# A change to a kernel

A Trainium2 kernel in raw Bass. Each change is traced through the code before it is run; then its result is given, and at the end why.

## The inputs

From the reference program:

~~~python
kernel_name = 'mk_xattn_seq_d4_seqx_r8_53e653'
~~~

The reference program's inputs, by name, type and shape:

~~~text
x: float32 [32, 64, 256]
ctx_2048: float32 [32, 64, 256]
mask_Bx1xSxS2_ff0: float32 [32, 1, 64, 64]
mask_BxS2_ik0: int32 [32, 64]
L0_xattn_Wn: float32 [64, 64]
L0_xattn_bn: float32 [64]
L0_xattn_Wm: float32 [64, 64]
L0_xattn_bm: float32 [64]
L0_xattn_Wl: float32 [64, 64]
L0_xattn_bl: float32 [64]
L0_xattn_Wo: float32 [64, 64]
L0_xattn_bo: float32 [64]
L1_xattn_ln1_scale: float32 [256]
L1_xattn_ln1_offset: float32 [256]
L1_xattn_wq1: float32 [256, 2048]
L1_xattn_bq1: float32 [2048]
L1_xattn_wk1: float32 [256, 2048]
L1_xattn_bk1: float32 [2048]
L1_xattn_wv1: float32 [256, 2048]
L1_xattn_bv1: float32 [2048]
L1_xattn_wo1: float32 [2048, 256]
L1_xattn_bo1: float32 [256]
L1_xattn_bias_k1: float32 [1, 1, 16, 128]
L1_xattn_bias_v1: float32 [1, 1, 16, 128]
L1_xattn_ln2_scale: float32 [256]
L1_xattn_ln2_offset: float32 [256]
L1_xattn_wq2: float32 [256, 2048]
L1_xattn_bq2: float32 [2048]
L1_xattn_wk2: float32 [256, 2048]
L1_xattn_bk2: float32 [2048]
L1_xattn_wv2: float32 [256, 2048]
L1_xattn_bv2: float32 [2048]
L1_xattn_wo2: float32 [2048, 256]
L1_xattn_bo2: float32 [256]
L1_xattn_bias_k2: float32 [1, 1, 16, 128]
L1_xattn_bias_v2: float32 [1, 1, 16, 128]
L1_xattn_ln_mlp_scale: float32 [256]
L1_xattn_ln_mlp_offset: float32 [256]
L1_xattn_w_fc1: float32 [256, 1024]
L1_xattn_b_fc1: float32 [1024]
L1_xattn_w_fc2: float32 [1024, 256]
L1_xattn_b_fc2: float32 [256]
L2_xattn_Wq: float32 [256, 256]
L2_xattn_bq: float32 [256]
L2_xattn_Wk: float32 [256, 64]
L2_xattn_bk: float32 [64]
L2_xattn_Wv: float32 [256, 64]
L2_xattn_bv: float32 [64]
L2_xattn_Wo: float32 [256, 256]
L2_xattn_bo: float32 [256]
L2_xattn_gamma: float32 [256]
L2_xattn_beta: float32 [256]
L3_xattn_q_w: float32 [256, 256]
L3_xattn_q_b: float32 [256]
L3_xattn_kv_w: float32 [256, 512]
L3_xattn_kv_b: float32 [512]
L3_xattn_out_w: float32 [256, 256]
L3_xattn_out_b: float32 [256]
L3_xattn_postnorm_w: float32 [256]
L3_xattn_mlp_w1: float32 [256, 1024]
L3_xattn_mlp_b1: float32 [1024]
L3_xattn_mlp_w2: float32 [1024, 256]
L3_xattn_mlp_b2: float32 [256]
~~~

## The kernel

This version passes the check below. Parts that the changes do not touch are left out, as marked.

~~~python
import concourse.bass as bass
from concourse import mybir
from contextlib import ExitStack
import numpy as np
F32 = mybir.dt.float32
F32R = mybir.dt.float32r
I32 = mybir.dt.int32
ALU = mybir.AluOpType
ACT = mybir.ActivationFunctionType
X_AXIS = mybir.AxisListType.X
B, T, D = 32, 64, 256
P = 128
PAIRS = B * T // P
KT = D // P
TOK = B * T
BLK = 512
NBLK = TOK // BLK
PPB = BLK // P
H1, K1 = 16, 128
HG = 4
# ... lines 21 to 23 left out
BANK, PSUM_BANKS = 512, 8
ds = bass.ds
class Mem:
    def __init__(self, nc, tag, psum=None):
        self.nc, self.tag, self.psum, self.stack, self.banks, self.sems = nc, tag, psum, ExitStack(), 0, []
# ... lines 29 to 38 left out
    def sb(self, name, shape, dt=F32):
        return self.stack.enter_context(self.nc.sbuf_tensor(f"{self.tag}_{name}", shape, dt))
    def ps(self, name, shape=(P, 512)):
        size, at = int(np.prod(shape[1:])), self.banks * BANK
        self.banks += -(-size // BANK)
        assert self.banks <= PSUM_BANKS, name
        view = self.psum[0:shape[0], at:at + size]
        dims = " ".join(f"d{n}" for n in range(len(shape) - 1))
        sizes = {f"d{n}": s for n, s in enumerate(shape[1:])}
        return view.rearrange(f"p ({dims}) -> p {dims}", **sizes) if len(shape) > 2 else view
    def sem(self, name):
        self.sems.append(self.stack.enter_context(self.nc.semaphore(f"{self.tag}_{name}")))
        return self.sems[-1]
# ... lines 52 to 58 left out
def load(nc, sp, loads, arrived):
    if not loads:
        return
    with nc.allow_non_contiguous_dma(reason="biases of interleaved keys and values: 512 words"):
        for dst, src in loads:
            sp.dma_start(dst, src).then_inc(arrived, 16)
    sp.wait_ge(arrived, 16 * len(loads))
# ... lines 66 to 73 left out
        rows = m.sb("rows", [5 * H1, 2, P])
# ... lines 75 to 77 left out
        cols_ps = m.ps("cols_ps", (P, 2, 5 * H1))
# ... lines 79 to 86 left out
        rows_in, cols_psum = m.sem("rows_in"), m.sem("cols_psum")
# ... lines 88 to 111 left out
            def _(pool):
                pool.memset(G.ident[:, :], 0.0).then_inc(ident_zero, 1)
                pool.wait_ge(ident_zero, 1)
                pool.affine_select(out=G.ident[:, :], in_=G.ident[:, :], compare_op=ALU.not_equal, fill=1.0,
                                   base=0, pattern=[[-1, P]], channel_multiplier=1).then_inc(ident_made, 1)
                pool.memset(G.minus_half[:, :], -0.5).then_inc(half_made, 1)
                pool.wait_ge(half_made, 1)
                for t in range(2):
                    for half in range(2):
                        ps = slice(half * PAIRS // 2, (half + 1) * PAIRS // 2)
                        pool.wait_ge(mv_done[t], ps.stop)
                        pool.tensor_scalar(rstd[t][:, ps], mv[t][:, ps, 1], 1e-5, None, ALU.add).then_inc(eps_added[t], 1)
                        pool.wait_ge(eps_added[t], half + 1)
                        pool.tensor_tensor(rstd[t][:, ps], rstd[t][:, ps], G.minus_half[:, 0:PAIRS // 2], ALU.pow).then_inc(rstd_done[t], 1)
# ... lines 126 to 147 left out
            def _(act):
                for p in range(PAIRS):
                    act.wait_ge(transposed, p + 1)
                    act.activation(G.ctx_hi[:, :, p * P:(p + 1) * P], ctx_psum[p % 3][:, :, :], ACT.Copy).then_inc(hi_done, 1)
                act.wait_ge(shift_done, 1)
                for p in range(PAIRS):
                    act.activation(G.xn[:, PAIRS + p, :], G.ctx_tok[:, p, :], ACT.Identity,
                                   bias=shift[:, p:p + 1], scale=rstd[0][:, p:p + 1])
# ... lines 156 to 195 left out
        prob = [m.sb(f"prob{i}", [P, 2, 2, D]) for i in range(2)]
# ... lines 197 to 200 left out
        rsum = m.sb("rsum", [P, 4])
        mix_ps = m.ps("mix_ps", (P, 2, D))
        y_ps = m.ps("y_ps", (P, 2, P))
        s_ps = [m.ps(f"s_ps{i}", (P, 2, D)) for i in range(2)]
        t_ps = [m.ps(f"t_ps{i}", (P, 2, D)) for i in range(2)]
        o_ps = m.ps("o_ps", (P, D))
        c_fixed, mix_psum, mix_done, s_psum = (m.sem(n) for n in ("c_fixed", "mix_psum", "mix_done", "s_psum"))
        max_done, exp_done, rsum_done, prob_done = (m.sem(n) for n in ("max_done", "exp_done", "rsum_done", "prob_done"))
        t_psum, t_act, t_dve = (m.sem(n) for n in ("t_psum", "t_act", "t_dve"))
        y_psum, y_done, o_psum, x_done = (m.sem(n) for n in ("y_psum", "y_done", "o_psum", "x_done"))
# ... lines 211 to 213 left out
            def _(pool):
                def body(j, front, back):
                    for q in range(2):
                        if front:
                            u = 2 * j + q
                            if back:
                                pool.wait_ge(y_psum, u - 1)
                            pool.tensor_copy(c_fix[q][:, :], G.ctx_tok[:, ds(u, 1), :]).then_inc(c_fixed, 1)
                body(0, True, False)
                with pool.Fori(1, STEPS) as j:
                    body(j, True, True)
# ... lines 225 to 335 left out
def phase_features(nc, G, tag, src, dst_hi, dst_lo, kind, eps=0.0, scale=None, offset=None,
                   update=False, mlp=None, loads=(), have_stats=True,
                   attention=None):
# ... lines 339 to 355 left out
        arrived = m.sem("arrived")
        if attention:
            i_att, wo_dram, bo_dram = attention
            wo, bo = m.sb("wo", [P, H1, D]), m.sb("bo", [1, D])
# ... lines 360 to 494 left out
                def normalize(b):
                    dve.wait_ge(rstd_done, b + 1)
                    dve.wait_ge(mv_done, PPB * (b + 1))
                    for p in range(PPB * b, PPB * (b + 1)):
                        if kind == "ln":
                            dve.tensor_scalar(normed[:, p, :], src[:, p, :], mv[:, p, 0:1], rstd[:, p:p + 1],
                                              ALU.subtract, ALU.mult).then_inc(normed_done, 1)
                        else:
                            dve.tensor_scalar(normed[:, p, :], src[:, p, :], rstd[:, p:p + 1], None,
                                              ALU.mult).then_inc(normed_done, 1)
# ... lines 505 to 539 left out
    w.loads = [(w.stage_qk[:, h, n, :, :], w.qk_dram[n][:, :, h * K1:(h + 1) * K1]) for h in range(2) for n in range(2)] + \
              [(w.stage_vo[:, :].rearrange("p (k n) -> p k n", k=KT), w.v_dram[:, :, 0:HG * K1])]
    return w
def phase_layer1_attention(nc, A, G, i, w):
    NI = NG * NBLK
    KP = T + 1
    CHUNKS = HG * PPB
    GROUPS = ((0, 6), (6, 12), (12, 16))
    stage_qk, stage_vo = w.stage_qk, w.stage_vo
    q_scale = float(K1) ** -0.5
    with Mem(nc, f"att{i}", G.psum) as m:
        q_sb = m.sb("q_sb", [P, HG, BLK])
        k_sb = m.sb("k_sb", [P, HG, 2 * PPB, KP])
        v_sb = m.sb("v_sb", [P, PPB, HG * K1])
        pt = m.sb("pt", [P, HG, 2, 2, 2, T])
# ... lines 555 to 558 left out
        soft = m.sb("soft", [P, CHUNKS, KP])
        prob = m.sb("prob", [P, CHUNKS, T])
        rmax, rsum, rinv = (m.sb(n, [P, CHUNKS]) for n in ("rmax", "rsum", "rinv"))
        bp_t = m.sb("bp_t", [P, 2, 2, 2, T])
        q_ps, k_ps = m.ps("q_ps"), m.ps("k_ps")
        s_ps = [m.ps(f"s_ps{n}", (P, b - a, KP)) for n, (a, b) in enumerate(GROUPS)]
        t_ps = [m.ps(f"t_ps{n}", (P, 2, 2, P)) for n in range(2)]
        o_full = m.ps("o_ps")
        v_ps = [q_ps, k_ps]
        flat = [t[:, :, :, :].rearrange("p h a n -> p (h a n)") for t in t_ps]
        c_ps = [q_ps, k_ps, flat[0], flat[1]]
        o_ps = [o_full[:, 0:D], flat[1][:, 0:D]]
# ... lines 571 to 575 left out
        q_psum, k_psum, v_psum, s_psum, t_psum, c_psum, o_psum, bt_psum = (m.sem(n) for n in
            ("q_psum", "k_psum", "v_psum", "s_psum", "t_psum", "c_psum", "o_psum", "bt_psum"))
# ... lines 578 to 580 left out
        max_done, shifted, exp_done, sum_done, inv_done, prob_ready = (m.sem(n) for n in
            ("max_done", "shifted", "exp_done", "sum_done", "inv_done", "prob_ready"))
# ... lines 583 to 585 left out
        with nc.Block() as block:
            @block.sync
            def _(sp):
                for g in range(NG):
                    for h in range(2 if g == 0 else 0, HG):
                        sp.wait_ge(wqk_ready, HG * g + h - 1)
                        for n in range(2):
                            head = HG * g + h
                            sp.dma_start(stage_qk[:, h % 2, n, :, :],
                                         w.qk_dram[n][:, :, head * K1:(head + 1) * K1]).then_inc(qk_in[h % 2], 16)
                    if g:
                        sp.wait_ge(wo_ready, g)
                        sp.dma_start(stage_vo[:, :].rearrange("p (k n) -> p k n", k=KT),
                                     w.v_dram[:, :, HG * K1 * g:HG * K1 * (g + 1)]).then_inc(vo_in, 16)
                    sp.wait_ge(wv_ready, g + 1)
                    sp.dma_start(stage_vo[:, :].rearrange("p (h n) -> p h n", h=HG),
                                 w.o_dram[:, HG * g:HG * (g + 1), :]).then_inc(vo_in, 16)
# ... lines 603 to 641 left out
                def scores(j):
                    pe.wait_ge(kb_ready, j // NBLK + 1)
                    if j:
                        pe.wait_ge(shifted, len(GROUPS) * j)
                    for n in range(CHUNKS):
                        h, c = divmod(n, PPB)
                        if c == 0:
                            pe.wait_ge(q_ready, HG * j + h + 1)
                            pe.wait_ge(k_ready, HG * j + h + 1)
                        pp, u = divmod(c, 2)
                        group = n // 6
                        for r in range(2):
                            batch = 4 * pp + 2 * r + u
                            mm = pe.matmul(s_ps[group][T * r:T * r + T, n % 6, :], q_sb[:, h, batch * T:(batch + 1) * T],
                                           k_sb[:, h, batch, :], start=True, stop=True)
                        if n + 1 == GROUPS[group][1]:
                            mm.then_inc(s_psum, 1)
                def turn(j, pair):
                    pe.wait_ge(prob_ready, len(GROUPS) * j + pair + 2)
                    if j:
                        pe.wait_ge(ot_ready, HG * j)
                        pe.wait_ge(x_added, PPB * j)
                    for h in range(2):
                        for pp in range(2):
                            n = PPB * (2 * pair + h) + 2 * pp
                            mm = pe.transpose(t_ps[pair][:, h, pp, :], prob[:, n:n + 2, :].rearrange("p c t -> p (c t)"), G.ident[:, :])
                    mm.then_inc(t_psum, 1)
# ... lines 669 to 705 left out
                def context(j):
                    for copied in v_ready:
                        pe.wait_ge(copied, 2 * j + 2)
                    pe.wait_ge(q_ready, HG * min(j + 2, NI))
                    pe.wait_ge(k_ready, HG * min(j + 2, NI))
                    for h in range(HG):
                        pe.wait_ge(pt_ready, 4 * j + 2 * (h // 2) + 2 if h < 2 else 4 * j + 4)
                        for p in range(PPB):
                            mm = pe.matmul(c_ps[h][:, p * P:(p + 1) * P], v_sb[:, p, h * K1:(h + 1) * K1],
                                           pt[:, h, p // 2, p % 2, :, :].rearrange("p u t -> p (u t)"), start=True, stop=True)
                        mm.then_inc(c_psum, 1)
# ... lines 717 to 755 left out
            def _(act):
                def exponent(j, group):
                    a, b = GROUPS[group]
                    act.wait_ge(shifted, len(GROUPS) * j + group + 1)
                    act.activation(soft[:, a:b, :], soft[:, a:b, :], ACT.Exp, scale=q_scale).then_inc(exp_done, 1)
# ... lines 761 to 767 left out
                for j in range(NI + 2):
# ... lines 769 to 783 left out
                    for h in range(HG):
                        if j < NI:
# ... lines 786 to 790 left out
                            act.activation(k_sb[:, h, :, 0:T], k_ps[:, :].rearrange("p (b t) -> p b t", t=T), ACT.Identity,
                                           bias=G.cols[:, i - 1, H1 + head:H1 + head + 1]).then_inc(k_ready, 1)
                        for pair in range(2 if h == 2 and 1 <= j <= NI else 0):
                            act.wait_ge(t_psum, 2 * (j - 1) + pair + 1)
                            for u in range(2):
                                half = slice(T * u, T * u + T)
# ... lines 797 to 800 left out
            def _(dve):
# ... lines 802 to 817 left out
                def normalize(j, group):
                    a, b = GROUPS[group]
                    done = len(GROUPS) * j + group + 1
                    dve.wait_ge(exp_done, done)
                    dve.tensor_reduce(rsum[:, a:b], soft[:, a:b, :], X_AXIS, ALU.add).then_inc(sum_done, 1)
                    dve.wait_ge(sum_done, done)
                    dve.reciprocal(rinv[:, a:b], rsum[:, a:b]).then_inc(inv_done, 1)
                    dve.wait_ge(inv_done, done)
                    if j:
                        dve.wait_ge(t_psum, 2 * j)
                    dve.tensor_tensor(prob[:, a:b, :], soft[:, a:b, 0:T],
                                      rinv[:, a:b].unsqueeze(2).to_broadcast([P, b - a, T]), ALU.mult).then_inc(prob_ready, 1)
# ... lines 830 to 840 left out
                def add_output(j, p):
                    pair = PPB * (j % NBLK) + p
                    dve.wait_ge(o_psum, PPB * j + p + 1)
                    dve.tensor_tensor(G.x_res[:, pair, :], o_ps[p % 2], G.x_res[:, pair, :], ALU.add).then_inc(x_added, 1)
                    if last_group(j):
                        dve.wait_ge(x_added, PPB * j + p + 1)
                        dve.bn_stats(G.stats[:, pair, :], G.x_res[:, pair, :])
# ... lines 848 to 885 left out
def phase_mlp(nc, G, tag, feat_hi, feat_lo, w, func, join_context=False, loads=()):
    LAG, RING = 2, 4
    with Mem(nc, tag, G.psum) as m:
# ... lines 889 to 895 left out
        arrived, b1_psum, b1_done, b2_added = (m.sem(n) for n in ("arrived", "b1_psum", "b1_done", "b2_added"))
        hid_psum, raw_done, hi_done, act_ready, out_psum, x_done = (m.sem(n) for n in
            ("hid_psum", "raw_done", "hi_done", "act_ready", "out_psum", "x_done"))
        with nc.Block() as block:
            @block.sync
            def _(sp):
                load(nc, sp, loads, arrived)
            @block.gpsimd
            def _(pool):
                for p in range(PAIRS):
                    pool.tensor_tensor(G.x_res[:, p, :], G.x_res[:, p, :], w.b2[:, :], ALU.add).then_inc(b2_added, 1)
                if join_context:
                    for k in range(KT):
                        for q in range(NBLK):
                            whole, hi, lo = (t[:, k, q * BLK:(q + 1) * BLK] for t in (G.ctx_f, G.ctx_hi, G.ctx_lo))
                            pool.tensor_tensor(whole, hi.bitcast(F32), lo.bitcast(F32), ALU.add)
            @block.tensor
            def _(pe):
                pe.transpose(hid_ps[0][:, 0:FT], w.b1_rows[:, :], G.ident[0:FT, 0:FT]).then_inc(b1_psum, 1)
                pe.wait_ge(b1_done, 1)
                def up(j, f, first):
# ... lines 917 to 919 left out
                    for k in range(KT):
                        cols = slice(f * P, (f + 1) * P)
# ... lines 922 to 927 left out
                def down(j, f, first):
                    pe.wait_ge(act_ready, FT * j + f + 1)
                    for p in range(PPB):
                        if f == 0 and not first:
                            pe.wait_ge(x_done, PPB * (j - 1) + p + 1)
                        cols = slice(p * P, (p + 1) * P)
# ... lines 934 to 949 left out
            def _(act):
                act.wait_ge(b1_psum, 1)
                act.activation(b1[:, :], hid_ps[0][:, 0:FT], ACT.Copy).then_inc(b1_done, 1)
                act.wait_ge(b1_done, 1)
                def block_of_tokens(j, first):
                    for f in range(FT):
                        n = FT * j + f
                        act.wait_ge(hid_psum, n + 1)
                        if not first or f >= 2:
                            act.wait_ge(act_ready, n - 1)
                        act.activation(act_raw[f % 2][:, :], hid_ps[f % RING][:, :], func, bias=b1[:, f:f + 1]).then_inc(raw_done, 1)
                block_of_tokens(0, True)
                with act.Fori(1, NBLK) as j:
                    block_of_tokens(j, False)
            @block.vector
            def _(dve):
# ... lines 966 to 982 left out
UNITS = 4
# ... lines 984 to 986 left out
MAKE_V, SCORE, EXP, NORMALIZE, TURN, VALUES, OUTPUT, ADD = 3, 2, 3, 4, 5, 6, 7, 7
# ... lines 988 to 993 left out
def narrow_operands(m, A, layer):
    two = layer == 2
    w = Operands()
    w.wq = m.sb(f"wq{layer}", [P, KT, D])
    w.wkv = m.sb(f"wkv{layer}", [P, KT, 2, 64] if two else [P, KT, 2 * D])
    w.wo = m.sb(f"wo{layer}", [P, KT, D])
    w.rows = m.sb(f"rows{layer}", [4 if two else 6, P])
    w.o_bias = m.sb(f"o_bias{layer}", [P, D])
    if not two:
        w.mask = m.sb(f"mask{layer}", [P, B * T], I32)
    if two:
        name = lambda n: A[f"L2_xattn_{n}"]
        q_bias = name("bq").rearrange("(v c g d) -> c g v d", v=8, c=2, g=2)
        w.loads = [(w.rows[c:c + 1, 64 * g:64 * g + 64].rearrange("o (v d) -> o v d", d=8), q_bias[c:c + 1, g]) for c in range(2) for g in range(2)] + \
# ... lines 1008 to 1013 left out
        bias = name("bo")
    else:
        name = lambda n: A[f"L3_xattn_{n}"]
        kv_bias = name("kv_b").rearrange("(c p w) -> w c p", c=2, w=2)
        w.loads = [(w.rows[0:2, :], name("q_b").rearrange("(c p) -> c p", p=P)),
                   (w.rows[2:4, :], kv_bias[0]), (w.rows[4:6, :], kv_bias[1]),
                   (w.wq[:, :, :], name("q_w").rearrange("(k p) n -> p k n", p=P)),
                   (w.wkv[:, :, :], name("kv_w").rearrange("(k p) n -> p k n", p=P)),
                   (w.wo[:, :, :], name("out_w").rearrange("(k p) n -> p k n", p=P)),
                   (w.mask[:, :], A["mask_BxS2_ik0"].rearrange("(o b) t -> o (b t)", o=1).partition_broadcast(P))]
        bias = name("out_b")
    w.loads.append((w.o_bias[:, :], bias.rearrange("(o n) -> o n", o=1).partition_broadcast(P)))
    return w
def phase_narrow_attention(nc, A, G, layer, w, dst, loads=()):
    two = layer == 2
    GR, NK = (8, 64) if two else (4, 128)
    HD = 8 if two else 16
    score_scale = float(HD) ** -0.5 if two else 1.0 / HD
    dropped = -1e30
    VR = 64 if two else P
    SKEW = 80 if two else 160
    with Mem(nc, f"l{layer}", G.psum) as m:
        kv_cols = 64 if two else D
        BV = 3 if two else 4
        KC = P if two else D
        wq = m.sb("wq", [P, KT, D]) if two else w.wq
        wk = m.sb("wk", [P, KT, KC])
        wv = m.sb("wv", [P, KT, kv_cols])
        wo = w.wo
        cols = m.sb("cols", [P, 8])
        mask = m.sb("mask", [P, B, NK])
        spread = m.sb("spread", [P, 8])
        odd_even = m.sb("odd_even", [P, 2])
        q_bd = [m.sb(f"q_bd{n}", [P, 2, 2, P] if two else [P, 2, 2, 8 * T]) for n in range(2)]
        k_bd = [m.sb(f"k_bd{n}", [P, 8, P] if two else [P, 2, 2 * P]) for n in range(2)]
        v_bd = [m.sb(f"v_bd{n}", [P, 2, 4 * SKEW] if two else [P, 2, 2, 4 * SKEW]) for n in range(2)]
        vx = m.sb("vx", [P, KT, 2 * T] if two else [P, KT, 2, 2, T])
        soft = [m.sb(f"soft{n}", [P, GR, NK]) for n in range(UNITS)]
        prob = [m.sb(f"prob{n}", [P, GR, NK]) for n in range(2)]
        pt = [m.sb(f"pt{n}", [P, 4, P]) for n in range(2)]
        ot = m.sb("ot", [P, 2, P])
        even_part = m.sb("even_part", [P, T])
        rmax, rsum, rinv = ([m.sb(f"{n}{r}", [P, GR]) for r in range(2)] for n in ("rmax", "rsum", "rinv"))
        s_ps = [m.ps(f"s_ps{n}") for n in range(2)]
        t_ps, c_ps, o_ps = m.ps("t_ps"), m.ps("c_ps", (P, P)), m.ps("o_ps", (P, D))
        q_ps = m.ps("q_ps", (P, 2, P))
        k_ps = m.ps("k_ps", (P, P) if two else (P, 2, 2, P))
        v_ps = m.ps("v_ps", (P, 1 if two else 2, kv_cols))
        mask_in, arrived, spread_made, q_zero, v_zero, bias_added = (m.sem(n) for n in
            ("mask_in", "arrived", "spread_made", "q_zero", "v_zero", "bias_added"))
        w_ready, cols_psum, cols_done, mask_done = (m.sem(n) for n in
            ("w_ready", "cols_psum", "cols_done", "mask_done"))
        vx_ready, q_psum, k_psum, v_psum, q_done, k_done, v_done = (m.sem(n) for n in
            ("vx_ready", "q_psum", "k_psum", "v_psum", "q_done", "k_done", "v_done"))
        s_psum, masked, max_done, shifted, exp_done, sum_done, inv_done, prob_ready = (m.sem(n) for n in
            ("s_psum", "masked", "max_done", "shifted", "exp_done", "sum_done", "inv_done", "prob_ready"))
        t_psum, pt_done, c_psum, even_done, ot_done, o_psum, x_done = (m.sem(n) for n in
# ... lines 1071 to 1074 left out
        with nc.Block() as block:
            @block.sync
            def _(sp):
                if two:
                    for g in range(2):
                        sp.dma_start(mask[64 * g:64 * g + 64, :, :],
                                     A["mask_Bx1xSxS2_ff0"].rearrange("b o q t -> q (b o) t")).then_inc(mask_in, 16)
                load(nc, sp, loads, arrived)
            @block.gpsimd
            def _(pool):
# ... lines 1085 to 1096 left out
                def body(j, front, back):
                    for i, at in unit_slots(j, front, back):
# ... lines 1099 to 1109 left out
                        if i == 1 and at(0):
                            pair = at(0)[0]
# ... lines 1112 to 1115 left out
            def _(pe):
# ... lines 1117 to 1120 left out
                def accumulate(out, products):
                    for n, (a, b) in enumerate(products):
                        mm = pe.matmul(out, a, b, start=(n == 0), stop=(n == len(products) - 1))
                    return mm
                def body(j, front, back):
                    for i, at in unit_slots(j, front, back):
# ... lines 1127 to 1134 left out
                        if at(SCORE):
                            pair, t, par = at(SCORE)
# ... lines 1137 to 1147 left out
                            mm.then_inc(s_psum, 1)
                        if i == 0 and at(0):
                            pair = at(0)[0]
                            x_new, ctx = (t[:, :, ds(pair * P, P)] for t in (G.feat_f, G.ctx_f))
                            wait(pe, q_done, 2 * pair)
# ... lines 1153 to 1155 left out
                            wait(pe, k_done, pair)
# ... lines 1157 to 1164 left out
                        if i == MAKE_V and at(MAKE_V):
                            pair = at(MAKE_V)[0]
                            pe.wait_ge(vx_ready, pair + 1)
                            wait(pe, v_done, pair)
# ... lines 1169 to 1172 left out
                        if at(OUTPUT) and at(OUTPUT)[1] == UNITS - 1:
                            pair = at(OUTPUT)[0]
                            pe.wait_ge(ot_done, UNITS * (pair + 1))
                            pe.wait_ge(x_done, pair + 1)
                            accumulate(o_ps[:, :], [(ot[:, c, :], wo[:, c, :]) for c in range(KT)]).then_inc(o_psum, 1)
                        if at(VALUES):
                            pair, t, par = at(VALUES)
                            n, b, c = UNITS * pair + t, t // 2, t % 2
                            pe.wait_ge(pt_done, n + 1)
                            pe.wait_ge(v_done, pair + 1)
                            wait(pe, ot_done, n)
                            v = v_bd[par][:, b, :] if two else v_bd[par][:, b, c, :]
                            accumulate(c_ps[0:VR, :], [(v[:, VR * q:VR * (q + 1)], pt[t % 2][:, q, :]) for q in range(4)]).then_inc(c_psum, 1)
                skewed(pe, STEPS, body)
            @block.scalar
            def _(act):
                act.wait_ge(cols_psum, 1)
                n_rows = w.rows.shape[0]
                act.activation(cols[:, 0:n_rows], c_ps[:, 0:n_rows], ACT.Copy).then_inc(cols_done, 1)
                act.wait_ge(cols_done, 1)
                if two:
                    act.wait_ge(q_zero, 2)
                act.wait_ge(v_zero, 2)
                halves = [slice(0, 64), slice(64, P)]
                def body(j, front, back):
                    for i, at in unit_slots(j, front, back):
                        if at(EXP):
                            act.wait_ge(shifted, number(at(EXP)) + 1)
                            tile = soft[at(EXP)[1]]
                            act.activation(tile[:, :, :], tile[:, :, :], ACT.Exp).then_inc(exp_done, 1)
                        if at(TURN):
                            act.wait_ge(t_psum, number(at(TURN)) + 1)
                            act.activation(pt[at(TURN)[1] % 2][:, :, :].rearrange("p q n -> p (q n)"), t_ps[:, :], ACT.Copy).then_inc(pt_done, 1)
                        prep, half = (at(0)[0], at(0)[2]) if at(0) else (None, None)
                        if prep is not None and i == 0 and two:
                            act.wait_ge(q_psum, prep + 1)
                            for c in range(2):
# ... lines 1210 to 1212 left out
                                a.then_inc(q_done, 1)
                        if prep is not None and i == 0 and not two:
# ... lines 1215 to 1218 left out
                            a.then_inc(k_done, 1)
                        if prep is not None and i == MAKE_V:
# ... lines 1221 to 1231 left out
                            a.then_inc(v_done, 1)
                        if at(VALUES):
                            n, b, c = number(at(VALUES)), at(VALUES)[1] // 2, at(VALUES)[1] % 2
                            act.wait_ge(c_psum, n + 1)
                            if two:
# ... lines 1237 to 1239 left out
                                a.then_inc(ot_done, 1)
# ... lines 1241 to 1245 left out
            def _(dve):
# ... lines 1247 to 1249 left out
                for k in range(KT):
# ... lines 1251 to 1260 left out
                    copied = dve.tensor_copy(wv[:, k, :], values)
                copied.then_inc(w_ready, 1)
                dve.memset(rmax[0][:, :], 0.0).then_inc(x_done, 1)
                dve.wait_ge(x_done, 1)
                if not two:
                    dve.wait_ge(spread_made, 3)
                    dve.tensor_reduce(odd_even[:, :], spread[:, :].rearrange("p (h e) -> p e h", e=2), X_AXIS, ALU.add).then_inc(mask_done, 1)
                    dve.memset(mask[:, :, T:2 * T], 0.0)
                if two:
                    dve.wait_ge(mask_in, 32)
                else:
                    dve.tensor_scalar(mask[:, :, 0:T], w.mask[:, :].rearrange("p (b t) -> p b t", b=B), 0, dropped,
                                      ALU.is_equal, ALU.mult).then_inc(mask_done, 1)
                    dve.wait_ge(mask_done, 2)
                dve.wait_ge(spread_made, 5 if two else 3)
                dve.wait_ge(cols_done, 1)
# ... lines 1277 to 1286 left out
                def add_output(pair):
                    dve.wait_ge(o_psum, pair + 1)
                    dve.wait_ge(bias_added, pair + 1)
                    x = dst[:, ds(pair, 1), :]
                    dve.tensor_tensor(x, o_ps[:, :], x, ALU.add).then_inc(x_done, 1)
                def body(j, front, back):
                    for i, at in unit_slots(j, front, back):
                        prep, half = (at(0)[0], at(0)[2]) if at(0) else (None, None)
                        if at(NORMALIZE):
                            n, t = number(at(NORMALIZE)), at(NORMALIZE)[1]
                            dve.wait_ge(exp_done, n + 1)
                            dve.tensor_reduce(rsum[t % 2][:, :], soft[t][:, :, :], X_AXIS, ALU.add).then_inc(sum_done, 1)
                            dve.wait_ge(sum_done, n + 1)
                            wait(dve, prob_ready, n - 1)
                            dve.reciprocal(rinv[t % 2][:, :], rsum[t % 2][:, :]).then_inc(inv_done, 1)
                        if prep is not None and i == 2:
                            make_vx(prep)
                        if at(SCORE):
                            pair, t, _ = at(SCORE)
                            n, b = UNITS * pair + t, t // 2
                            s3 = s_ps[t % 2][:, :].rearrange("p (g t) -> p g t", g=GR)
                            dve.wait_ge(s_psum, n + 1)
                            wait(dve, prob_ready, n - 3)
                            dve.scalar_tensor_tensor(soft[t][:, :, :], s3, score_scale,
                                                     mask[:, ds(2 * pair + b, 1), :].to_broadcast([P, GR, NK]),
                                                     ALU.mult, ALU.add).then_inc(masked, 1)
                            dve.wait_ge(masked, n + 1)
                            wait(dve, shifted, n - 1)
                            dve.tensor_reduce(rmax[t % 2][:, :], soft[t][:, :, :], X_AXIS, ALU.max).then_inc(max_done, 1)
                        if prep is not None and i == 0 and two:
                            dve.wait_ge(k_psum, prep + 1)
                            dve.scalar_tensor_tensor(k_bd[half][:, :, :], k_ps[:, :].unsqueeze(1).to_broadcast([P, 8, P]),
                                                     cols[:, 2:3], spread[:, :].unsqueeze(2).to_broadcast([P, 8, P]),
                                                     ALU.add, ALU.mult).then_inc(k_done, 1)
                        if prep is not None and i < 2 and not two:
                            c = i
                            dve.wait_ge(q_psum, prep + 1)
                            for b in range(2):
                                q = dve.scalar_tensor_tensor(
                                    q_bd[half][:, c, b, :].rearrange("p (h t) -> p h t", h=8),
                                    q_ps[:, c, b * T:(b + 1) * T].unsqueeze(1).to_broadcast([P, 8, T]),
                                    cols[:, c:c + 1], spread[:, :].unsqueeze(2).to_broadcast([P, 8, T]),
                                    ALU.add, ALU.mult)
                            q.then_inc(q_done, 1)
                        if at(ADD) and at(ADD)[1] == UNITS - 1:
                            add_output(at(ADD)[0])
                        if at(VALUES) and not two:
                            n, b, c = number(at(VALUES)), at(VALUES)[1] // 2, at(VALUES)[1] % 2
                            dve.wait_ge(even_done, n + 1)
# ... lines 1336 to 1341 stand in the diff
    G = Global()
    with Mem(nc, "g") as m:
        G.psum = m.stack.enter_context(nc.psum_tensor("psum", [P, PSUM_BANKS * BANK], F32))
        G.x_res = m.sb("x_res", [P, PAIRS, D])
        G.ident = m.sb("ident", [P, P])
        G.minus_half = m.sb("minus_half", [P, 2 * PAIRS])
        G.stats = m.sb("stats", [P, PAIRS, 6])
        G.ctx_f = m.sb("ctx_f", [P, KT, TOK])
        layer2 = narrow_operands(m, A, 2)
        with Mem(nc, "split") as ms:
            G.ctx_hi = ms.sb("ctx_hi", [P, KT, TOK], F32R)
            G.ctx_lo = ms.sb("ctx_lo", [P, KT, TOK], F32R)
            G.cols = ms.sb("cols", [P, 2, 5 * H1])
            G.bvo = ms.sb("bvo", [P, D])
            with Mem(nc, "c") as mc:
                G.ctx_tok = mc.sb("ctx_tok", [P, PAIRS, D])
                G.w_t = mc.sb("w_t", [P, 4, P])
                G.bias0 = mc.sb("bias0", [P, 4])
                G.obias = mc.sb("obias", [P, 1])
                G.xn = mc.sb("xn", [P, 2 * PAIRS, D])
                phase_setup(nc, A, G)
                phase_layer0(nc, A, G)
            G.bias_prob = ms.sb("bias_prob", [P, PAIRS, H1 + 1])
            feat = [ms.sb(n, [P, KT, TOK], F32R) for n in ("feat_hi", "feat_lo")]
            G.feat_hi, G.feat_lo = feat
            for i in (1, 2):
                with Mem(nc, f"w{i}") as mw:
                    w = attention_operands(mw, A, i)
                    phase_features(nc, G, f"ln{i}", G.x_res, *feat, "ln", 1e-5,
                                   A[f"L1_xattn_ln{i}_scale"], A[f"L1_xattn_ln{i}_offset"], loads=w.loads,
                                   attention=(i, A[f"L1_xattn_wo{i}"], A[f"L1_xattn_bo{i}"]))
                    phase_layer1_attention(nc, A, G, i, w)
            with Mem(nc, "m1") as mm:
                mlp = mlp_operands(mm, *(A[f"L1_xattn_{n}"] for n in ("w_fc1", "b_fc1", "w_fc2", "b_fc2")))
                mlp = mlp_split(mm, mlp, loaded=False)
                phase_features(nc, G, "ln3", G.x_res, *feat, "ln", 1e-5,
                               A["L1_xattn_ln_mlp_scale"], A["L1_xattn_ln_mlp_offset"], mlp=mlp)
                phase_mlp(nc, G, "mlp1", *feat, mlp, ACT.Gelu, join_context=True, loads=layer2.loads)
        attn_out = m.sb("attn_out", [P, PAIRS, D])
        mlp = mlp_operands(m, *(A[f"L3_xattn_{n}"] for n in ("mlp_w1", "mlp_b1", "mlp_w2", "mlp_b2")))
        with Mem(nc, "narrow") as mn:
# ... lines 1383 to 1389 stand in the diff
        with Mem(nc, "three") as mt:
            feat = [mt.sb(n, [P, KT, TOK], F32R) for n in ("feat_hi", "feat_lo")]
            mlp = mlp_split(mt, mlp, loaded=True)
            phase_features(nc, G, "rms", attn_out, *feat, "rms", 1e-6, A["L3_xattn_postnorm_w"], mlp=mlp, have_stats=False)
            phase_mlp(nc, G, "mlp3", *feat, mlp, ACT.Gelu_apprx_tanh)
        phase_store(nc, G.x_res, out)
def phase_store(nc, src, out):
    with Mem(nc, "st") as m:
        stored = m.sem("stored")
        with nc.Block() as block:
            @block.sync
            def _(sp):
                sp.dma_start(out.rearrange("(p b) t d -> (b t) p d", b=2), src[:, :, :]).then_inc(stored, 16)
                sp.wait_ge(stored, 16)
def kernel(**inputs):
    import numpy as _np
    import concourse.bacc as _bacc
    from concourse import mybir as _mybir
    from concourse.bass_utils import run_bass_kernel_spmd as _run
    nc = _bacc.Bacc("TRN2", target_bir_lowering=False, num_devices=1)
    arrays, args = {}, {}
    for name, value in inputs.items():
        a = _np.ascontiguousarray(value)
        arrays[f"in_{name}"] = a
        args[name] = nc.dram_tensor(f"in_{name}", a.shape, _mybir.dt.from_np(a.dtype), kind="ExternalInput").ap()
    out = nc.dram_tensor("out_0", (B, T, D), F32, kind="ExternalOutput").ap()
    build(nc, args, out)
    r = _run(nc, [arrays], core_ids=[0])
    return r.results[0]["out_0"]
~~~

## The check

Each version is built for the chip and then run in the instruction-level simulator with its race detector on. The run must end, and the outputs must be finite and agree with the reference within bounds. A version can fail by a data race, a semaphore race, a deadlock, NaN or inf, wrong values, a read of memory that it has not written, or a refusal by the build. The simulator fills memory that was never written with NaN and refuses most reads of bytes that still belong to an earlier tile.

## Change 1, to the kernel above

~~~diff
--- before.py
+++ after.py
@@ -1336,6 +1336,254 @@
                             dve.scalar_tensor_tensor(ot[:, c, b * T:(b + 1) * T], c_ps[:, T:2 * T], odd_even[:, 1:2],
                                                      even_part[:, :], ALU.mult, ALU.add).then_inc(ot_done, 1)
                 skewed(dve, STEPS, body)
+def phase_grouped_attention(nc, A, G, w, dst, loads=()):
+    HD, TILES, ROWS = 8, 4, 32
+    HALVES = 2
+    score_scale = float(HD) ** -0.5
+    with Mem(nc, "l2", G.psum) as m:
+        wq, wk = m.sb("wq", [P, KT, D]), m.sb("wk", [P, KT, P])
+        cols, bv_wide, one = m.sb("cols", [P, 4]), m.sb("bv_wide", [P, P]), m.sb("one", [1, P])
+        mask = m.sb("mask", [P, B, T])
+        folded, spread = m.sb("folded", [P, ROWS]), m.sb("spread", [P, 4])
+        q_sb, k_bd = m.sb("q_sb", [P, 2, 2, 2, T]), m.sb("k_bd", [P, 2, 4, P])
+        v_bd = m.sb("v_bd", [P, 2, 2, 2, 2 * ROWS])
+        soft = m.sb("soft", [P, 2, TILES, 4, 2, T])
+        prob = m.sb("prob", [P, TILES, 2, 4, T])
+        pt = m.sb("pt", [P, 2, TILES, 2, 2, P])
+        rmax, rsum, rinv = (m.sb(n, [P, HALVES, 16]) for n in ("rmax", "rsum", "rinv"))
+        ot = m.sb("ot", [P, 2, P])
+        s_ps, t_ps = m.ps("s_ps", (P, TILES, 4, 2, T)), m.ps("t_ps", (P, 2, 2, 2, P))
+        p_bank, c_bank = m.ps("p_bank"), m.ps("c_bank")
+        q_ps, k_ps, v_ps = p_bank[:, 0:D].rearrange("p (c n) -> p c n", c=2), p_bank[:, D:D + P], p_bank[:, D + P:D + P + 64]
+        c_ps, o_ps = c_bank[:, 0:D].rearrange("p (b c t) -> p b c t", b=2, c=2), c_bank[:, 0:D]
+        cols_ps, bias_ps = p_bank[:, 0:4], c_bank[:, 0:D]
+        mask_in, arrived, v_zero, folded_made, spread_made, one_made = (m.sem(n) for n in
+            ("mask_in", "arrived", "v_zero", "folded_made", "spread_made", "one_made"))
+        w_ready, cols_psum, cols_done, bv_done, bias_psum, bias_done = (m.sem(n) for n in
+            ("w_ready", "cols_psum", "cols_done", "bv_done", "bias_psum", "bias_done"))
+        p_psum, q_done, v_done, k_done = (m.sem(n) for n in ("p_psum", "q_done", "v_done", "k_done"))
+        s_psum, masked, max_done, shifted, exp_done, sum_done, inv_done, prob_ready = (m.sem(n) for n in
+            ("s_psum", "masked", "max_done", "shifted", "exp_done", "sum_done", "inv_done", "prob_ready"))
+        t_psum, pt_done, c_psum, ot_done, o_psum, x_done = (m.sem(n) for n in
+            ("t_psum", "pt_done", "c_psum", "ot_done", "o_psum", "x_done"))
+        def there(pair):
+            return 0 <= pair < PAIRS
+        def tiles(half):
+            return slice(2 * half, 2 * half + 2)
+        def wide(t, p, half):
+            return t[:, p % 2, tiles(half), :, :, :]
+        with nc.Block() as block:
+            @block.sync
+            def _(sp):
+                for c in range(2):
+                    sp.dma_start(mask[T * c:T * c + T, :, :],
+                                 A["mask_Bx1xSxS2_ff0"].rearrange("b o q t -> q (b o) t")).then_inc(mask_in, 16)
+                load(nc, sp, loads, arrived)
+            @block.gpsimd
+            def _(pool):
+                def subtract(p, half):
+                    pool.wait_ge(max_done, 2 * p + half + 1)
+                    s = wide(soft, p, half).rearrange("p i v b t -> p (i v b) t")
+                    pool.tensor_tensor(s, s, rmax[:, half, :].unsqueeze(2).to_broadcast([P, 16, T]), ALU.subtract).then_inc(shifted, 1)
+                def normalize(p, half):
+                    pool.wait_ge(inv_done, 2 * p + half + 1)
+                    if p:
+                        pool.wait_ge(t_psum, 2 * p + half - 1)
+                    for n in range(2):
+                        i = 2 * half + n
+                        pool.tensor_tensor(prob[:, i, :, :, :].rearrange("p b v t -> p v b t"), soft[:, p % 2, i, :, :, :],
+                                           rinv[:, half, 8 * n:8 * n + 8].rearrange("p (v b) -> p v b", v=4).unsqueeze(3)
+                                           .to_broadcast([P, 4, 2, T]), ALU.mult).then_inc(prob_ready, 1)
+                pool.memset(v_bd[:, :, :, :, :], 0.0).then_inc(v_zero, 1)
+                pool.memset(one[:, :], 1.0).then_inc(one_made, 1)
+                for t in range(PAIRS + 2):
+                    if there(t - 2):
+                        normalize(t - 2, 0)
+                    if there(t - 1):
+                        subtract(t - 1, 0)
+                    if there(t - 2):
+                        normalize(t - 2, 1)
+                    if there(t - 1):
+                        subtract(t - 1, 1)
+            @block.tensor
+            def _(pe):
+                def accumulate(out, products):
+                    for n, (a, b) in enumerate(products):
+                        mm = pe.matmul(out, a, b, start=(n == 0), stop=(n == len(products) - 1))
+                    return mm
+                def project(p):
+                    x_new, ctx = (t[:, :, p * P:(p + 1) * P] for t in (G.feat_f, G.ctx_f))
+                    if p:
+                        pe.wait_ge(k_done, p)
+                    for c in range(2):
+                        accumulate(q_ps[:, c, :], [(wq[:, k, c * P:(c + 1) * P], x_new[:, k, :]) for k in range(KT)])
+                    accumulate(k_ps, [(wk[:, k, :], ctx[:, k, :]) for k in range(KT)])
+                    accumulate(v_ps, [(ctx[:, k, :], w.wkv[:, k, 1, :]) for k in range(KT)]).then_inc(p_psum, 1)
+                def scores(p):
+                    pe.wait_ge(q_done, p + 1)
+                    pe.wait_ge(k_done, p + 1)
+                    if p:
+                        pe.wait_ge(masked, 2 * p)
+                    for b in range(2):
+                        for i in range(TILES):
+                            rows = slice(ROWS * i, ROWS * (i + 1))
+                            mm = pe.matmul(s_ps[:, i, :, b, :], q_sb[rows, p % 2, b, :, :].rearrange("p c t -> p (c t)"),
+                                           k_bd[rows, p % 2, :, b * T:(b + 1) * T], start=True, stop=True)
+                    mm.then_inc(s_psum, 1)
+                def turn(p, half):
+                    pe.wait_ge(prob_ready, 4 * p + 2 * half + 2)
+                    if p or half:
+                        pe.wait_ge(pt_done, 2 * p + half)
+                    for n in range(2):
+                        for b in range(2):
+                            for q in range(2):
+                                mm = pe.transpose(t_ps[:, n, b, q, :],
+                                                  prob[:, 2 * half + n, b, 2 * q:2 * q + 2, :].rearrange("p v t -> p (v t)"), G.ident[:, :])
+                    mm.then_inc(t_psum, 1)
+                def context(p):
+                    pe.wait_ge(pt_done, 2 * p + 2)
+                    pe.wait_ge(v_done, p + 1)
+                    if p:
+                        pe.wait_ge(x_done, p)
+                    for b in range(2):
+                        for q in range(2):
+                            for i in range(TILES):
+                                mm = pe.matmul(c_ps[ROWS * i:ROWS * (i + 1), b, :, :].rearrange("p c t -> p (c t)"),
+                                               v_bd[:, p % 2, b, i % 2, ROWS * q:ROWS * (q + 1)], pt[:, p % 2, i, b, q, :],
+                                               start=(q == 0), stop=(q == 1))
+                    mm.then_inc(c_psum, 1)
+                def outputs(p):
+                    pe.wait_ge(ot_done, p + 1)
+                    for c in range(2):
+                        pe.matmul(o_ps, ot[:, c, :], w.wo[:, c, :], start=(c == 0), stop=False)
+                    pe.matmul(o_ps, one[:, :], w.o_bias[0:1, :], start=False, stop=True).then_inc(o_psum, 1)
+                pe.transpose(cols_ps, w.rows[:, :], G.ident[0:4, 0:4]).then_inc(cols_psum, 1)
+                pe.wait_ge(bv_done, 1)
+                accumulate(bias_ps, [(bv_wide[:, :], w.wo[:, c, :]) for c in range(2)]).then_inc(bias_psum, 1)
+                pe.wait_ge(w_ready, 1)
+                pe.wait_ge(bias_done, 1)
+                pe.wait_ge(one_made, 1)
+                for t in range(PAIRS + 3):
+                    if there(t - 1):
+                        scores(t - 1)
+                    if there(t - 3):
+                        context(t - 3)
+                    if there(t - 2):
+                        turn(t - 2, 0)
+                    if there(t - 3):
+                        outputs(t - 3)
+                    if there(t):
+                        project(t)
+                    if there(t - 2):
+                        turn(t - 2, 1)
+            @block.scalar
+            def _(act):
+                def exponent(p, half):
+                    act.wait_ge(shifted, 2 * p + half + 1)
+                    s = wide(soft, p, half).rearrange("p i v b t -> p (i v b t)")
+                    act.activation(s, s, ACT.Exp).then_inc(exp_done, 1)
+                def move_turned(p, half):
+                    act.wait_ge(t_psum, 2 * p + half + 1)
+                    act.activation(pt[:, p % 2, tiles(half), :, :, :].rearrange("p i b q n -> p (i b q n)"),
+                                   t_ps[:, :, :, :, :].rearrange("p i b q n -> p (i b q n)"), ACT.Copy).then_inc(pt_done, 1)
+                def move_projected(p):
+                    act.wait_ge(p_psum, p + 1)
+                    if p >= 2:
+                        act.wait_ge(s_psum, p - 1)
+                        act.wait_ge(c_psum, p - 1)
+                    for c in range(2):
+                        a = act.activation(q_sb[:, p % 2, :, c, :], q_ps[:, c, :].rearrange("p (b t) -> p b t", b=2),
+                                           ACT.Identity, bias=cols[:, c:c + 1])
+                    a.then_inc(q_done, 1)
+                    for b in range(2):
+                        for u in range(2):
+                            a = act.activation(
+                                v_bd[T * u:T * u + T, p % 2, b, :, :].rearrange("p h (q x) -> p h q x", x=16)[:, :, 0:4:3, 8 * u:8 * u + 8],
+                                v_ps[T * b:T * b + T, :].rearrange("p (h q u d) -> p h q u d", h=2, q=2, u=2)[:, :, :, u, :], ACT.Copy)
+                    a.then_inc(v_done, 1)
+                def move_context(p):
+                    act.wait_ge(c_psum, p + 1)
+                    if p:
+                        act.wait_ge(o_psum, p)
+                    act.activation(ot[:, :, :].rearrange("p c (b t) -> p b c t", b=2), c_ps, ACT.Copy).then_inc(ot_done, 1)
+                act.wait_ge(cols_done, 1)
+                act.wait_ge(v_zero, 1)
+                for t in range(PAIRS + 3):
+                    if there(t - 2):
+                        exponent(t - 2, 1)
+                    if there(t - 3):
+                        move_context(t - 3)
+                    if there(t - 2):
+                        move_turned(t - 2, 0)
+                    if there(t):
+                        move_projected(t)
+                    if there(t - 1):
+                        exponent(t - 1, 0)
+                    if there(t - 2):
+                        move_turned(t - 2, 1)
+            @block.vector
+            def _(dve):
+                def add_mask(p, half):
+                    if half == 0:
+                        dve.wait_ge(s_psum, p + 1)
+                    if p >= 2:
+                        dve.wait_ge(prob_ready, 4 * (p - 2) + 2 * half + 2)
+                    dve.scalar_tensor_tensor(wide(soft, p, half).rearrange("p i v b t -> p (i v) (b t)"),
+                                             s_ps[:, tiles(half), :, :, :].rearrange("p i v b t -> p (i v) (b t)"), score_scale,
+                                             mask[:, 2 * p:2 * p + 2, :].rearrange("p b t -> p (b t)").unsqueeze(1)
+                                             .to_broadcast([P, 8, P]), ALU.mult, ALU.add).then_inc(masked, 1)
+                    dve.wait_ge(masked, 2 * p + half + 1)
+                    if p:
+                        dve.wait_ge(shifted, 2 * p + half - 1)
+                    dve.tensor_reduce(rmax[:, half, :], wide(soft, p, half).rearrange("p i v b t -> p (i v b) t"),
+                                      X_AXIS, ALU.max).then_inc(max_done, 1)
+                def invert(p, half):
+                    dve.wait_ge(exp_done, 2 * p + half + 1)
+                    dve.tensor_reduce(rsum[:, half, :], wide(soft, p, half).rearrange("p i v b t -> p (i v b) t"),
+                                      X_AXIS, ALU.add).then_inc(sum_done, 1)
+                    dve.wait_ge(sum_done, 2 * p + half + 1)
+                    if p:
+                        dve.wait_ge(prob_ready, 4 * (p - 1) + 2 * half + 2)
+                    dve.reciprocal(rinv[:, half, :], rsum[:, half, :]).then_inc(inv_done, 1)
+                def place_keys(p):
+                    dve.wait_ge(q_done, p + 1)
+                    dve.wait_ge(v_done, p + 1)
+                    if p >= 2:
+                        dve.wait_ge(s_psum, p - 1)
+                    dve.scalar_tensor_tensor(k_bd[:, p % 2, :, :], k_ps.unsqueeze(1).to_broadcast([P, 4, P]), cols[:, 2:3],
+                                             spread[:, :].unsqueeze(2).to_broadcast([P, 4, P]), ALU.add, ALU.mult).then_inc(k_done, 1)
+                def add_output(p):
+                    dve.wait_ge(o_psum, p + 1)
+                    dve.tensor_tensor(dst[:, p, :], o_ps, dst[:, p, :], ALU.add).then_inc(x_done, 1)
+                for k in range(KT):
+                    dve.tensor_copy(wk[:, k, :].rearrange("p (g c) -> p g c", g=2), w.wkv[:, k, 0, :].unsqueeze(1).to_broadcast([P, 2, 64]))
+                    copied = dve.tensor_copy(wq[:, k, :].rearrange("p (g v d) -> p g v d", g=4, v=8),
+                                             w.wq[:, k, :].rearrange("p (v g d) -> p g v d", v=8, g=4))
+                copied.then_inc(w_ready, 1)
+                dve.tensor_reduce(folded[:, :], G.ident[:, :].rearrange("p (i r) -> p r i", i=TILES), X_AXIS, ALU.add).then_inc(folded_made, 1)
+                dve.wait_ge(folded_made, 1)
+                dve.tensor_reduce(spread[:, :], folded[:, :].rearrange("p (v d) -> p v d", v=4), X_AXIS, ALU.add).then_inc(spread_made, 1)
+                dve.wait_ge(cols_psum, 1)
+                dve.tensor_copy(cols[:, :], cols_ps).then_inc(cols_done, 1)
+                dve.wait_ge(cols_done, 1)
+                dve.tensor_copy(bv_wide[:, :], cols[:, 3:4].to_broadcast([P, P])).then_inc(bv_done, 1)
+                dve.wait_ge(spread_made, 1)
+                dve.wait_ge(bias_psum, 1)
+                dve.tensor_tensor(w.o_bias[:, :], w.o_bias[:, :], bias_ps, ALU.add).then_inc(bias_done, 1)
+                dve.wait_ge(mask_in, 32)
+                for t in range(PAIRS + 3):
+                    if there(t - 1):
+                        add_mask(t - 1, 0)
+                    if there(t - 2):
+                        invert(t - 2, 1)
+                    if there(t - 1):
+                        add_mask(t - 1, 1)
+                    if there(t):
+                        place_keys(t)
+                    if there(t - 1):
+                        invert(t - 1, 0)
+                    if there(t - 3):
+                        add_output(t - 3)
 class Global:
     pass
 def build(nc, A, out):
@@ -1383,7 +1631,7 @@
             G.feat_f = mn.sb("feat_f", [P, KT, TOK])
             layer3 = narrow_operands(mn, A, 3)
             phase_features(nc, G, "ft2", G.x_res, G.feat_f, None, "plain")
-            phase_narrow_attention(nc, A, G, 2, layer2, G.x_res, loads=layer3.loads)
+            phase_grouped_attention(nc, A, G, layer2, G.x_res, loads=layer3.loads)
             phase_features(nc, G, "ln4", G.x_res, G.feat_f, None, "ln", 1e-6,
                            A["L2_xattn_gamma"], A["L2_xattn_beta"], update=True, have_stats=False)
             phase_narrow_attention(nc, A, G, 3, layer3, attn_out, loads=mlp.w_loads + mlp.small_loads)
~~~

### Trace

1. Inventory, one line per hunk.
   - Hunk 1 adds `phase_grouped_attention` on `Mem(nc, "l2", G.psum)`, with `s_ps`, `t_ps`, `p_bank` and `c_bank` in PSUM. New SBUF buffers are `wq`, `wk`, `cols`, `bv_wide`, `one`, `mask`, `folded`, `spread`, `q_sb`, `k_bd`, `v_bd`, `soft`, `prob`, `pt`, `rmax`, `rsum`, `rinv` and `ot`. It adds about thirty semaphores and five unrolled engine streams skewed over `t`.
   - Hunk 2 replaces the layer 2 call of `phase_narrow_attention` by the new phase, with the same loads.

2. PSUM banks. `s_ps` has 4·4·2·64 = 2048 words, which is 4 banks. `t_ps` has 2·2·2·128 = 1024 words, 2 banks. `p_bank` and `c_bank` take one each, so the sum is 8 and `assert self.banks <= PSUM_BANKS` holds. In `p_bank` the parts end at 256 + 128 + 64 = 448 of 512 words.

3. Do the score matmuls put different row tiles into one bank? Tile `i` reads SBUF partitions 32i to 32i+31, and `s_ps[:, i, ...]` is 512 words, exactly bank i. Each row tile has a bank of its own, so no two row tiles share a PSUM bank, which the Trainium skill's PSUM page says different row tiles cannot access at the same time. The operand shapes are [32, 128] stationary and [32, 4, 64] moving, with output [128, 4, 64].

4. Do the accumulation groups in `c_bank` clear each other? For quadrant i the order is b=0 q=0 (start), b=0 q=1, then b=1 q=0 (start), b=1 q=1. The second start clears bits of the bank × quadrant, not data, and the b=0 group is finished by then. The sums survive. The groups in `p_bank` are also one after another.

5. Who shares `p_bank`? ACT reads `q_ps` and `v_ps` after `p_psum`; DVE reads `k_ps` only after `dve.wait_ge(q_done, p + 1)` and `dve.wait_ge(v_done, p + 1)`; PE rewrites after `pe.wait_ge(k_done, p)`. The three are ordered. `cols_ps` is read before `bv_done`, and PE waits for `bias_done` before project(0).

6. Sharing in `c_bank`: `outputs(p)` waits for `ot_done` p+1, so ACT has read `c_ps`. `context(p)` waits for `x_done` p, so DVE has read `o_ps` of pair p-1. No overlap there.

7. Soft, max and sum chain. `masked`, `max_done`, `shifted`, `exp_done`, `sum_done` and `inv_done` all reach 2p+half+1 after (p, half). DVE calls invert(0,0) at t=1, then invert(0,1) and invert(1,0) at t=2, which agrees with that order. `prob_ready` reaches 4p+2·half+2. Rewriting `soft[p % 2]` waits for 4(p-2)+2·half+2, the normalize of p-2. Rewriting `rmax` waits for `shifted` 2p+half-1, the subtract of p-1. These line up.

8. Reuse of `prob` and `pt`. Normalize waits for `t_psum` 2p+half-1, which is turn(p-1, half). `move_turned(p, 0)` at t=p+2 follows `move_context(p-1)` on ACT, which waited for `c_psum` p, so context(p-2) has read that half of `pt`.

9. Reuse of `q_sb` and `v_bd` in `move_projected(p)`, on ACT at t=p:
   `if p >= 2:` / `act.wait_ge(s_psum, p - 1)` / `act.wait_ge(c_psum, p - 1)`.
   The counts are right for safety: scores(p-2) gives `s_psum` p-1, and context(p-2) gives `c_psum` p-1. Is context(p-2) issued on PE before something that itself needs `move_projected(p)`? The PE loop must be run by hand.

10. PE by hand, in the printed order scores(t-1), context(t-3), turn(t-2, 0), outputs(t-3), project(t), turn(t-2, 1):
   - t=0: project(0), `p_psum` = 1.
   - t=1: scores(0), `s_psum` = 1; project(1), `p_psum` = 2.
   - t=2: scores(1); turn(0,0); project(2), `p_psum` = 3; turn(0,1).
   - t=3: scores(2) first, then context(0).
   So `c_psum` is still 0 when PE arrives at scores(2), whose first line is `pe.wait_ge(q_done, p + 1)`, that is `q_done` ≥ 3.

11. ACT by hand:
   - t=0: move_projected(0), `q_done` = 1, with no reuse wait.
   - t=1: move_projected(1), `q_done` = 2; exponent(0,0).
   - t=2: exponent(0,1); move_turned(0,0); move_projected(2).
   move_projected(2) passes `p_psum` ≥ 3 and `s_psum` ≥ 1, then meets `act.wait_ge(c_psum, 1)`. The only increment of `c_psum` in this phase is `mm.then_inc(c_psum, 1)` in `context`, and its first call is context(0) in PE's t=3, behind scores(2).

12. Can either side go round the other? ACT holds `q_done` at 2 until `c_psum` is 1; PE holds `c_psum` at 0 until `q_done` is 3. The third increment of `q_done` is the `a.then_inc(q_done, 1)` of move_projected(2), after the two waits. Each engine works through its own instruction stream, and PE's pull-ahead covers only LDWEIGHTS, while matmuls stay in program order. No other line increments either semaphore. The cycle is closed and does not depend on timing.

13. Are the streams able to get that far? scores(0) and scores(1) need `q_done` 1, 2 and `k_done` 1, 2, and place_keys(0), place_keys(1) have no reuse wait. scores(1) needs `masked` 2, from add_mask(0,0) and add_mask(0,1) at DVE t=1, before DVE's place_keys(1). project(2) needs `k_done` 2. turn(0,0) needs `prob_ready` 2, and turn(0,1) needs `prob_ready` 4 and `pt_done` 1; ACT supplies move_turned(0,0) before move_projected(2). Even a block in the preliminaries would only be an earlier hang.

14. Remaining operands, briefly. GpSimd touches only SBUF: `soft`, `rmax`, `rinv`, `prob`, `v_bd`, `one`. The `v_bd` copy has three free dims [2, 2, 8] on both sides. `normalize` writes `prob` with three free dims [4, 2, 64], and its `rinv` slice 8n+2v+b follows the reduce order (i v b). `w.rows` is [4, P] for `two`, matching `G.ident[0:4, 0:4]`. No build objection appears from the printed lines.

15. Weighing. Banks, accumulation groups and the buffer-reuse counts examined are consistent, and no unordered access was found ahead of pair 2. The certain fault is the circular wait at pair 2: scores(2) waits on `q_done` 3, move_projected(2) on `c_psum` 1, and context(0) stands behind scores(2). The forecast is a deadlock on every schedule.

Verdict before the run: it deadlocks (chance of passing: 3 in 100).

### Result

The version deadlocked.

~~~text
DeadlockException: Deadlock detected!
simulate(): machine quiescent with 16 timeline(s) still parked — deadlock:
  core 0 I-13380: parked on SemWait { wait: SyncWait { sync_type: semaphore, id: 145, ant_name: Some("l2_inv_done"), wait_mode: sem_ge_imm, wait_value: Some(3), wait_reg: None }, receive_overhead_ns: 8 }
  core 0 I-13632: parked on SemWait { wait: SyncWait { sync_type: semaphore, id: 154, ant_name: Some("l2_q_done"), wait_mode: sem_ge_imm, wait_value: Some(3), wait_reg: None }, receive_overhead_ns: 12 }
  core 0 I-14595: parked on SemWait { wait: SyncWait { sync_type: semaphore, id: 196, ant_name: Some("l2_c_psum"), wait_mode: sem_ge_imm, wait_value: Some(1), wait_reg: None }, receive_overhead_ns: 8 }
  core 0 I-14936: parked on SemWait { wait: SyncWait { sync_type: semaphore, id: 154, ant_name: Some("l2_q_done"), wait_mode: sem_ge_imm, wait_value: Some(3), wait_reg: None }, receive_overhead_ns: 11 }
[cut]
~~~

## Trying a fix

Step 12 found it: parked `l2_c_psum` 1 is `move_projected(2)`; `l2_q_done` 3 fits `scores(2)` and `place_keys(2)`, behind which `l2_inv_done` 3 starves. Reordering PE alone fails, since `context(0)` also needs the later `move_turned(0, 1)`. `v_bd` needs a third slot. The message is cut.

~~~diff
--- before.py
+++ after.py
@@ -1347,5 +1347,5 @@
         folded, spread = m.sb("folded", [P, ROWS]), m.sb("spread", [P, 4])
         q_sb, k_bd = m.sb("q_sb", [P, 2, 2, 2, T]), m.sb("k_bd", [P, 2, 4, P])
-        v_bd = m.sb("v_bd", [P, 2, 2, 2, 2 * ROWS])
+        v_bd = m.sb("v_bd", [P, 3, 2, 2, 2 * ROWS])
         soft = m.sb("soft", [P, 2, TILES, 4, 2, T])
         prob = m.sb("prob", [P, TILES, 2, 4, T])
@@ -1450,5 +1450,5 @@
                             for i in range(TILES):
                                 mm = pe.matmul(c_ps[ROWS * i:ROWS * (i + 1), b, :, :].rearrange("p c t -> p (c t)"),
-                                               v_bd[:, p % 2, b, i % 2, ROWS * q:ROWS * (q + 1)], pt[:, p % 2, i, b, q, :],
+                                               v_bd[:, p % 3, b, i % 2, ROWS * q:ROWS * (q + 1)], pt[:, p % 2, i, b, q, :],
                                                start=(q == 0), stop=(q == 1))
                     mm.then_inc(c_psum, 1)
@@ -1491,5 +1491,6 @@
                     if p >= 2:
                         act.wait_ge(s_psum, p - 1)
-                        act.wait_ge(c_psum, p - 1)
+                    if p >= 3:
+                        act.wait_ge(c_psum, p - 2)
                     for c in range(2):
                         a = act.activation(q_sb[:, p % 2, :, c, :], q_ps[:, c, :].rearrange("p (b t) -> p b t", b=2),
@@ -1499,5 +1500,5 @@
                         for u in range(2):
                             a = act.activation(
-                                v_bd[T * u:T * u + T, p % 2, b, :, :].rearrange("p h (q x) -> p h q x", x=16)[:, :, 0:4:3, 8 * u:8 * u + 8],
+                                v_bd[T * u:T * u + T, p % 3, b, :, :].rearrange("p h (q x) -> p h q x", x=16)[:, :, 0:4:3, 8 * u:8 * u + 8],
                                 v_ps[T * b:T * b + T, :].rearrange("p (h q u d) -> p h q u d", h=2, q=2, u=2)[:, :, :, u, :], ACT.Copy)
                     a.then_inc(v_done, 1)
~~~

With three slots, `move_projected(p)` waits only for `context(p - 3)`, which PE issues before `project(p)`. Recounting all five streams over one `t` gives no circular wait. The `memset` clears all three slots. The cost is 256 words per partition, and layer 3's buffers in the same scope total more. The remaining risk is a wrong value that the deadlock hid, in the channel order of left-out loads, for example. Chance of passing: 80 in 100.

The patched version passed the check.

The run confirms that the circular wait is gone and that the values agree with the reference; the patched version was not run on a chip. The patch cures the fault and costs 256 words of SBUF per partition. The forecast has two slips. Four streams loop over `t`, not "all five". `move_projected(p)` does not wait "only for `context(p - 3)`": it also waits for `p_psum` p+1 and, from pair 2, for `s_psum` p-1. That `v_bd` "needs a third slot" is more than the run shows: a third slot is enough, but another order of calls on several engines was not tried.

## Why change 1 failed

In the skewed streams `v_bd` is written at trip p and read at trip p+3. With two slots the writer of pair p waits for `context(p - 2)`, which PE issues one trip later, behind `scores(p)`, and `scores(p)` needs the `q_done` that this writer gives after its wait. With three slots the awaited reader is `context(p - 3)`, ahead of `project(p)` on PE. Before the change, layer 2 ran `phase_narrow_attention`, which passed. The Trainium skill's architecture page gives each engine its own instruction stream, synchronized only through semaphores, so a chip would hang too (not run).

The trace in hindsight. The forecast was right, and by the real cause. Steps 10 to 12 decided it.

Step 1 is false in "five unrolled engine streams skewed over `t`": four streams (Pool, PE, ACT, DVE) loop over `t`; sync only issues loads.

The recounted bank sum of 8, the 30 semaphores and the wait values in steps 7 to 9 hold.

The failing run settles step 13's question whether the streams reach pair 2 at all. The patched version retains the bank sharing and accumulation order of steps 3 to 6, with no fault reported there by the simulator.

To carry over. When a buffer of n slots is reused in streams skewed over pairs, find the trip in which the reader of pair p-n is issued, and check that neither that reader nor anything ahead of it on its engine waits, directly or through another engine, for what the writer's engine signals after the reuse wait of pair p.
